# A change to a kernel

A Trainium2 kernel in Tile for eight cores. Each change is traced through the code before it is run; then its result is given, and at the end why.

## The inputs

From the reference program:

~~~python
kernel_name = 'mk_sandwich_d1_jaxref_r4_20619d'
~~~

The reference program's inputs, by name, type and shape, before any split over the cores:

~~~text
L0_attn_hidden_states: bfloat16 [2, 2048, 256]
L0_attn_wq: bfloat16 [256, 1024]
L0_attn_wk: bfloat16 [256, 1024]
L0_attn_wv: bfloat16 [256, 1024]
L0_attn_wo: bfloat16 [1024, 256]
L0_attn_rel_bias: bfloat16 [32, 16]
L0_ffn_gate_w: bfloat16 [8, 256]
L0_ffn_gate_b: bfloat16 [8]
L0_ffn_expert_w: bfloat16 [8, 256, 256]
L0_ffn_expert_b: bfloat16 [8, 256]
~~~

## The kernel

This version passes the check below.

~~~python
import math
import numpy as np
from concourse import bass, mybir
from concourse.kernels.custom_comms.mesh import (
    tile_mesh_allgather_device,
    tile_mesh_alltoall_device,
)
from concourse.masks import make_identity
F32 = mybir.dt.float32
F16 = mybir.dt.float16
BF16 = mybir.dt.bfloat16
I32 = mybir.dt.int32
U32 = mybir.dt.uint32
ACT = mybir.ActivationFunctionType
ALU = mybir.AluOpType
GROUPS = [list(range(8))]
EPS = 1e-5
def input_shard_spec():
    return {}
def _bucket(rel):
    nb = 16
    out = np.where(rel > 0, nb, 0)
    rp = np.abs(rel)
    safe = np.maximum(rp, 1).astype(np.float32)
    large = 8 + (
        np.log(safe / np.float32(8)) / np.float32(math.log(16.0)) * np.float32(8)
    ).astype(np.int32)
    large = np.minimum(large, 15)
    return out + np.where(rp < 8, rp, large)
def _onehot():
    rel = 255 - np.arange(512)
    m = np.zeros((32, 513), np.float32)
    m[_bucket(rel), np.arange(512)] = 1.0
    m[31, 512] = 1.0
    m[15, :] -= 1.0
    return m
def kernel(tc, ins, outs):
    nc = tc.nc
    x = ins["L0_attn_hidden_states"]
    wq, wk, wv, wo = (ins["L0_attn_" + n] for n in ("wq", "wk", "wv", "wo"))
    relb = ins["L0_attn_rel_bias"]
    gate_w, gate_b = ins["L0_ffn_gate_w"], ins["L0_ffn_gate_b"]
    ew, eb = ins["L0_ffn_expert_w"], ins["L0_ffn_expert_b"]
    out = outs[0]
    x_flat = x.rearrange("b s d -> (b s) d")
    out_flat = out.rearrange("b s d -> (b s) d")
    onehot = nc.inline_tensor(_onehot().astype(mybir.dt.np(BF16)), name="onehot_c")
    scratch = nc.dram_tensor("bias_scratch", [2, 512], BF16)
    pid = nc.sync.partition_id()
    from contextlib import ExitStack
    with ExitStack() as st:
        const = st.enter_context(tc.tile_pool(name="const", bufs=1))
        work = st.enter_context(tc.tile_pool(name="work", bufs=2))
        ptp = st.enter_context(tc.tile_pool(name="ptp", bufs=16))
        PS = bass.MemoryType.PSUM
        ps_acc = st.enter_context(tc.tile_pool(name="ps_acc", bufs=1, space=PS))
        ps_m = st.enter_context(tc.tile_pool(name="ps_m", bufs=2, space=PS))
        scores_pool = ExitStack()
        ps_s = scores_pool.enter_context(tc.tile_pool(name="ps_s", bufs=2, space=PS))
        ET = mybir.EngineType
        st.enter_context(
            tc.manual_schedule(engines={ET.PE, ET.Activation, ET.DVE, ET.SP, ET.Pool})
        )
        x_own = const.tile([128, 4, 256], BF16, name="x_own")
        def load_own(s):
            nc.sync.dma_start(
                out=x_own[:, s, :], in_=x_flat[bass.ds(pid * 128 + s * 1024, 128), :]
            )
        w_s = {}
        def load_w(n, w):
            t = const.tile([128, 2, 128], BF16, name="w_" + n)
            nc.sync.dma_start(
                out=t[:],
                in_=w[:, bass.ds(pid * 128, 128)].rearrange("(k p) f -> p k f", p=128),
            )
            w_s[n] = t
        load_own(0)
        load_own(1)
        rb = const.tile([32, 2], BF16, name="rb")
        nc.sync.dma_start(out=rb[:], in_=relb[:, bass.ds(pid * 2, 2)])
        load_w("k", wk)
        load_w("q", wq)
        load_w("v", wv)
        load_own(2)
        load_own(3)
        oh = const.tile([32, 513], BF16, name="oh")
        nc.scalar.dma_start(out=oh[:], in_=onehot[:, :])
        wz = const.tile([128, 512], BF16, name="wz")
        nc.vector.memset(wz[:], 0.0)
        eps_t = const.tile([128, 1], F32, name="eps_t")
        nc.vector.memset(eps_t[:], EPS)
        ident = const.tile([128, 128], F16, name="ident")
        make_identity(nc, ident[:])
        jflip = const.tile([128, 128], BF16, name="jflip")
        nc.gpsimd.memset(jflip[:], 0.0)
        nc.gpsimd.affine_select(
            out=jflip[:], in_=jflip[:], compare_op=ALU.not_equal, fill=1.0,
            base=-127, pattern=[[1, 128]], channel_multiplier=1,
        )
        identb = const.tile([128, 128], BF16, name="identb")
        nc.vector.tensor_copy(identb[:], ident[:])
        ones_f = const.tile([128, 1], F32, name="ones_f")
        nc.vector.memset(ones_f[:], 1.0)
        ones_h = const.tile([128, 1], F16, name="ones_h")
        nc.vector.memset(ones_h[:], 1.0)
        eb_s = const.tile([128, 8 * 256], BF16, name="eb_s")
        row0 = const.tile([128, 128], BF16, name="row0")
        wo_s = const.tile([128, 8, 256], BF16, name="wo_s")
        ew_s = const.tile([128, 8, 2, 256], BF16, name="ew_s")
        gw_s = const.tile([8, 256], BF16, name="gw_s")
        gb_s = const.tile([128, 8], BF16, name="gb_s")
        def late_loads():
            nc.sync.dma_start(out=wo_s[:], in_=wo.rearrange("(r p) d -> p r d", p=128))
            nc.sync.dma_start(
                out=ew_s[:], in_=ew.rearrange("e (h p) d -> p e h d", p=128)
            )
            nc.sync.dma_start(out=gw_s[:], in_=gate_w[:, :])
            nc.sync.dma_start(out=gb_s[:], in_=gate_b[None, :].to_broadcast([128, 8]))
            nc.gpsimd.memset(eb_s[:], 0.0)
            nc.sync.dma_start(
                out=eb_s[0:1, :], in_=eb.rearrange("e o -> (e o)")[None, :]
            )
            nc.gpsimd.memset(row0[:], 0.0)
            nc.gpsimd.memset(row0[0:1, :], 1.0)
        def rsqrt_act(dst, var):
            sd = work.tile([128, 1], F32, name="rs_sd")
            nc.scalar.activation(sd[:], var, ACT.Sqrt, bias=eps_t[:])
            nc.vector.reciprocal(dst, sd[:])
        def rsqrt_seed(dst, var, eps=EPS):
            v = work.tile([128, 1], F32, name="rs_v")
            h = work.tile([128, 1], F32, name="rs_h")
            nc.vector.tensor_scalar(v[:], var, eps, None, ALU.add)
            nc.vector.tensor_scalar(
                dst.bitcast(I32), v[:].bitcast(I32), -0.5, float(0x5F3759DF), ALU.mult, ALU.add
            )
            nc.vector.tensor_scalar(h[:], v[:], -0.5, None, ALU.mult)
            return h
        def rsqrt_newton(dst, h):
            t = work.tile([128, 1], F32, name="rs_t")
            for _ in range(3):
                nc.vector.scalar_tensor_tensor(
                    t[:], dst, h[:, 0:1], dst, ALU.mult, ALU.mult
                )
                nc.vector.scalar_tensor_tensor(dst, t[:], 1.5, dst, ALU.add, ALU.mult)
                yield
        def ln_stats(src, tag):
            stt = work.tile([128, 6], F32, name="l_st" + tag)
            mv = work.tile([128, 2], F32, name="l_mv" + tag)
            rs = work.tile([128, 1], F32, name="l_rs" + tag)
            nc.vector.bn_stats(stt[:], src)
            nc.vector.bn_aggr(mv[:], stt[:])
            return mv, rs
        def ln_apply(dst, src, mv, rs):
            nc.vector.tensor_scalar(
                dst, src, mv[:, 0:1], rs[:], ALU.subtract, ALU.mult
            )
        c_far = const.tile([128, 2], F32, name="c_far")
        et = const.tile([128, 2, 384], BF16, name="et")
        hk = const.tile([128, 2, 384], BF16, name="hk")
        def bias_table_a():
            pb = ps_acc.tile([128, 512], F32, name="acc0")
            nc.tensor.matmul(pb[0:2, :], rb[:], oh[:, 0:512], start=True, stop=True)
            eb2 = const.tile([2, 512], BF16, name="eb2")
            nc.scalar.activation(eb2[:], pb[0:2, :], ACT.Exp)
            nc.sync.dma_start(out=scratch[:, :], in_=eb2[:])
            for h in range(2):
                base = scratch[h, 0:384]
                ap = bass.AP(tensor=base.tensor, offset=base.offset, ap=[[1, 128], [1, 384]])
                nc.sync.dma_start(out=hk[:, h, :], in_=ap)
            pc = ps_m.tile([128, 256], F32, name="misc")
            for h in range(2):
                nc.tensor.matmul(
                    pc[:, h : h + 1], rb[:, h : h + 1].to_broadcast([32, 128]),
                    oh[:, 512:513], start=True, stop=True,
                )
            nc.scalar.activation(c_far[:], pc[:, 0:2], ACT.Exp)
        def bias_table_b():
            for h in range(2):
                pf = ps_acc.tile([128, 512], F32, name=f"acc{h}")
                nc.tensor.matmul(pf[:, 0:384], jflip[:], hk[:, h, :], start=True, stop=True)
                nc.vector.tensor_copy(et[:, h, :], pf[:, 0:384])
        xs = [const.tile([128, 2, 128], F16, name=f"xs{s}") for s in range(4)]
        xall = [const.tile([128, 8, 256], F16, name=f"xall{s}") for s in range(4)]
        stats = {}
        def tok_stats(s):
            stats[s] = ln_stats(x_own[:, s, :], f"x{s}")
        def tok_rs(s):
            mv, rs = stats[s]
            rsqrt_act(rs[:], mv[:, 1:2])
        xns = {}
        def tok_norm(s):
            mv, rs = stats[s]
            xns[s] = work.tile([128, 256], F16, name="p_xn")
            ln_apply(xns[s][:], x_own[:, s, :], mv, rs)
        def tok_send(s):
            pt = ps_m.tile([128, 2, 128], F16, name="misc")
            for k in range(2):
                nc.tensor.transpose(
                    pt[:, k, :], xns[s][:, k * 128 : (k + 1) * 128], ident[:]
                )
            nc.vector.tensor_copy(xs[s][:], pt[:])
            tile_mesh_allgather_device(
                tc, xall[s][:], xs[s][:].rearrange("p k t -> p (k t)"),
                "R P F -> S P R F", replica_groups=GROUPS,
            )
        def tok_background(s):
            tok_stats(s)
            yield
            mv, rs = stats[s]
            h = rsqrt_seed(rs[:], mv[:, 1:2])
            yield
            yield from rsqrt_newton(rs[:], h)
            tok_norm(s)
            yield
            yield
            yield from take()
            tok_send(s)
        def warm(n, dst=None):
            if dst is None:
                dst = ps_s.tile([128, 2, 512], F32, name="S")[:, 0, :]
            for _ in range(n):
                nc.tensor.matmul(dst, wz[:, 0:128], wz[:], start=True, stop=True)
        KT, QT, VL, VR = {}, {}, {}, {}
        for b in range(2):
            KT[b] = const.tile([128, 2048], F16, name=f"kt_{b}")
            QT[b] = const.tile([128, 2048], F16, name=f"qt_{b}")
            VL[b] = const.tile([128, 16, 2, 65], BF16, name=f"vl_{b}")
            VR[b] = const.tile([128, 16, 2, 65], BF16, name=f"vr_{b}")
            nc.gpsimd.memset(VL[b][:, :, :, 64:65], 1.0)
        def xslice(s, j):
            return xall[s][:, 2 * j : 2 * j + 2, :].rearrange(
                "p r (k t) -> p r k t", k=2
            )
        later = []
        room = [True]
        def take():
            while not room[0]:
                yield
            room[0] = False
        def proj(n, s, j, eng=None):
            b, o = s // 2, (s % 2) * 1024 + j * 256
            dst = (KT if n == "k" else QT)[b][:, o : o + 256]
            pp = ps_m.tile([128, 256], F32, name="misc")
            for k in range(2):
                nc.tensor.matmul(
                    pp[:], w_s[n][:, k, :], xslice(s, j)[:, :, k, :],
                    start=k == 0, stop=k == 1,
                )
            if eng is nc.scalar:
                nc.scalar.copy(dst, pp[:])
            else:
                later.append(lambda: nc.vector.tensor_copy(dst, pp[:]))
        def proj_v(s, j):
            b, t0 = s // 2, (s % 2) * 8 + j * 2
            pv = ps_m.tile([128, 2, 128], F32, name="misc")
            for t in range(2):
                for k in range(2):
                    nc.tensor.matmul(
                        pv[:, t, :], xslice(s, j)[:, t, k, :], w_s["v"][:, k, :],
                        start=k == 0, stop=k == 1,
                    )
            def evac():
                nc.vector.tensor_copy(
                    VL[b][:, t0 : t0 + 2, :, 0:64],
                    pv[:].rearrange("p t (h d) -> p t h d", h=2),
                )
                for h in range(2):
                    nc.gpsimd.tensor_scalar(
                        VR[b][:, t0 : t0 + 2, h, :], VL[b][:, t0 : t0 + 2, h, :],
                        c_far[:, h : h + 1], 0.0, ALU.mult, ALU.add,
                    )
            later.append(evac)
        def flush():
            while later:
                later.pop(0)()
        rall = const.tile([128, 64], F32, name="rall")
        sends = [const.tile([128, 8, 128], BF16, name=f"send{s}") for s in range(4)]
        recvs = [const.tile([128, 8, 128], BF16, name=f"recv{s}") for s in range(4)]
        def scores(b, qc, kp):
            s = ps_s.tile([128, 2, 512], F32, name="S")
            for j in range(2):
                kt = kp * 2 + j
                for h in range(2):
                    r = slice(h * 64, h * 64 + 64)
                    nc.tensor.matmul(
                        s[:, h, j * 256 : (j + 1) * 256],
                        KT[b][r, kt * 128 : (kt + 1) * 128],
                        QT[b][r, qc * 256 : (qc + 1) * 256],
                        start=True, stop=True,
                    )
            return s
        def expo(s):
            p = ptp.tile([128, 2, 512], BF16, name="P")
            nc.scalar.activation(p[:], s[:], ACT.Exp)
            return p
        def band(qc, kp, p):
            for j in range(2):
                kt = kp * 2 + j
                blocks = [q for q in (2 * qc, 2 * qc + 1) if abs(q - kt) <= 1]
                if blocks:
                    lo = j * 256 + (blocks[0] - 2 * qc) * 128
                    w = 128 * len(blocks)
                    c0 = (blocks[0] - kt) * 128 + 128
                    nc.vector.tensor_tensor(
                        p[:, :, lo : lo + w], p[:, :, lo : lo + w], et[:, :, c0 : c0 + w],
                        ALU.mult,
                    )
        def av(b, qc, kp, p, accs, first, last):
            for j in range(2):
                kt = kp * 2 + j
                for h in range(2):
                    for qb in range(2):
                        V = VR if kt - (2 * qc + qb) >= 2 else VL
                        c = (h * 2 + qb) * 65
                        for half in range(2):
                            r = slice(half * 64, half * 64 + 64)
                            nc.tensor.matmul(
                                accs[half][:, c : c + 65],
                                p[r, h, j * 256 + qb * 128 : j * 256 + (qb + 1) * 128],
                                V[b][r, kt, h, :],
                                start=first and j == 0 and h == 0 and qb == 0,
                                stop=last and j == 1,
                                skip_group_check=True,
                            )
        def finish(b, qc, accs):
            tmp = work.tile([128, 260], F32, name="f_tmp")
            nc.vector.tensor_copy(tmp[:], accs[0][:, 0:260])
            sm = work.tile([128, 2, 2, 65], F32, name="f_sum")
            nc.vector.tensor_tensor(
                sm[:].rearrange("p h q d -> p (h q d)"), tmp[:], accs[1][:, 0:260], ALU.add
            )
            yield
            i = (b * 8 + qc) * 4
            r = rall[:, i : i + 4]
            nc.vector.reciprocal(r, sm[:, :, :, 64].rearrange("p h q -> p (h q)"))
            o = work.tile([128, 2, 2, 64], BF16, name="f_o")
            nc.vector.tensor_tensor(
                o[:].rearrange("p q h d -> p h q d"),
                sm[:, :, :, 0:64],
                r.rearrange("p (h q) -> p h q", h=2)[:, :, :, None].to_broadcast([128, 2, 2, 64]),
                ALU.mult,
            )
            yield
            yield
            yield from take()
            s = b * 2 + qc // 4
            pt = ps_m.tile([128, 256], BF16, name="misc")
            for qb in range(2):
                nc.tensor.transpose(
                    pt[:, qb * 128 : (qb + 1) * 128],
                    o[:, qb].rearrange("p h d -> p (h d)"),
                    identb[:],
                )
            if b * 8 + qc < 15:
                yield
            q8 = (qc % 4) * 2
            nc.vector.tensor_copy(
                sends[s][:, q8 : q8 + 2, :].rearrange("p r t -> p (r t)"), pt[:]
            )
            if qc % 4 == 3:
                tile_mesh_alltoall_device(
                    tc, recvs[s][:], sends[s][:], replica_groups=GROUPS
                )
        x1 = const.tile([128, 4, 256], F32, name="x1")
        x2T = const.tile([128, 4, 2, 128], F16, name="x2T")
        psums = const.tile([128, 4, 2], F32, name="psums")
        pall = [const.tile([128, 8, 2], F32, name=f"pall{b}") for b in range(2)]
        pmine = [const.tile([128, 2], F32, name=f"pmine{b}") for b in range(2)]
        def out_proj(s):
            po = ps_m.tile([128, 256], F32, name="misc")
            for r in range(8):
                nc.tensor.matmul(
                    po[:], recvs[s][:, r, :], wo_s[:, r, :], start=r == 0, stop=r == 7
                )
            return po
        def pool_tokens(s, xn):
            bank = ps_m.tile([128, 512], F16, name="misc")
            pt = bank[:, 0:256].rearrange("p (k t) -> p k t", k=2)
            pq = bank[:, 256:260].bitcast(F32)
            for k in range(2):
                nc.tensor.matmul(
                    pq[:, k : k + 1], xn[:, k * 128 : (k + 1) * 128], ones_h[:],
                    start=True, stop=True,
                )
            for k in range(2):
                nc.tensor.transpose(pt[:, k, :], xn[:, k * 128 : (k + 1) * 128], ident[:])
            return pq, pt
        def pool_share(s, pq, pt):
            b = s // 2
            if s % 2 == 0:
                nc.vector.tensor_copy(psums[:, s, :], pq)
            else:
                nc.vector.tensor_tensor(pmine[b][:], pq, psums[:, s - 1, :], ALU.add)
                tile_mesh_allgather_device(
                    tc, pall[b][:], pmine[b][:], "R P F -> S P R F", replica_groups=GROUPS
                )
            nc.vector.tensor_copy(x2T[:, s, :, :], pt)
        def residual(s, po, rs):
            nc.vector.scalar_tensor_tensor(
                x1[:, s, :], po[:], rs[:, 0:1], x_own[:, s, :], ALU.mult, ALU.add
            )
        def shift(s, mv, rs):
            c = work.tile([128, 1], F32, name="po_c")
            nc.vector.tensor_tensor(c[:], mv[:, 0:1], rs[:], ALU.mult)
            nc.vector.tensor_scalar(
                x1[:, s, :], x1[:, s, :], c[:, 0:1], None, ALU.subtract
            )
        def post(s):
            def rsq(mv, rs):
                h = rsqrt_seed(rs[:], mv[:, 1:2])
                yield
                yield from rsqrt_newton(rs[:], h)
            yield from take()
            pp = out_proj(s)
            yield
            po = work.tile([128, 256], F32, name="po_s")
            nc.vector.tensor_copy(po[:], pp[:])
            yield
            mva, rsa = ln_stats(po[:], "a")
            yield
            yield from rsq(mva, rsa)
            residual(s, po, rsa)
            yield
            mv, rs = ln_stats(x1[:, s, :], "b")
            yield
            yield from rsq(mv, rs)
            xn = work.tile([128, 256], F16, name="po_xn")
            ln_apply(xn[:], x1[:, s, :], mv, rs)
            yield
            yield
            yield from take()
            pq, pt = pool_tokens(s, xn)
            yield
            pool_share(s, pq, pt)
            yield
            shift(s, mva, rsa)
        ewT = const.tile([128, 2, 8 * 256], BF16, name="ewT")
        gwT = const.tile([128, 2, 8], F32, name="gwT")
        gbz = const.tile([128, 8], F32, name="gbz")
        def expert_prep(e):
            pt = ps_m.tile([128, 2, 256], BF16, name="misc")
            for k in range(2):
                for h in range(2):
                    nc.tensor.transpose(
                        pt[:, k, h * 128 : (h + 1) * 128],
                        ew_s[:, e, h, k * 128 : (k + 1) * 128],
                        identb[:],
                    )
            later.append(
                lambda: nc.vector.tensor_copy(ewT[:, :, e * 256 : (e + 1) * 256], pt[:])
            )
        def gate_prep():
            pt = ps_m.tile([128, 2, 8], BF16, name="misc")
            for k in range(2):
                nc.tensor.transpose(
                    pt[:, k, :], gw_s[:, k * 128 : (k + 1) * 128], identb[0:8, 0:8]
                )
            def evac():
                nc.vector.tensor_scalar(gwT[:], pt[:], 1.0 / 2048, None, ALU.mult)
                nc.vector.memset(gbz[:], 0.0)
                nc.vector.tensor_copy(gbz[0:1, :], gb_s[0:1, :])
            later.append(evac)
        idxs, dgap = {}, {}
        def gate_sums(b):
            ps = work.tile([128, 2], F32, name="g_ps")
            nc.vector.tensor_reduce(
                ps[:], pall[b][:].rearrange("p r k -> p k r"), mybir.AxisListType.X, ALU.add
            )
            return ps
        def gate_mm(ps):
            pg = ps_m.tile([128, 2, 8], F32, name="misc")
            nc.tensor.matmul(pg[0:1, 0, :], ones_f[:], gbz[:], start=True, stop=False)
            for k in range(2):
                nc.tensor.matmul(
                    pg[0:1, 0, :], ps[:, k : k + 1], gwT[:, k, :], start=False, stop=k == 1
                )
            for k in range(2):
                nc.tensor.matmul(
                    pg[:, 1, :], ps[:, k : k + 1].to_broadcast([128, 128]), gwT[:, k, :],
                    start=k == 0, stop=k == 1,
                )
            return pg
        def gate_top(b, pg):
            top1 = work.tile([1, 8], F32, name="g_top1")
            idx = const.tile([1, 8], U32, name=f"g_idx{b}")
            nc.vector.max(top1[:], pg[0:1, 0, :])
            nc.vector.max_index(idx[:], top1[:], pg[0:1, 0, :])
            idxs[b] = idx
            lg = work.tile([128, 8], F32, name="g_lg")
            nc.vector.tensor_tensor(lg[:], pg[:, 1, :], gb_s[:], ALU.add)
            top = const.tile([128, 8], F32, name=f"g_top{b}")
            nc.vector.max(top[:], lg[:])
            d = const.tile([128, 1], F32, name=f"g_d{b}")
            nc.vector.tensor_tensor(d[:], top[:, 0:1], top[:, 1:2], ALU.subtract)
            dgap[b] = d
        nratio, epsg = {}, {}
        def gate_values(b):
            th = work.tile([128, 1], F32, name="g_th")
            nc.scalar.activation(th[:], dgap[b][:], ACT.Tanh, scale=0.5)
            yield
            yield
            g = work.tile([128, 1], F32, name="g_g")
            nc.vector.tensor_scalar(g[:], th[:], 1.0, None, ALU.add)
            rg = work.tile([128, 1], F32, name="g_rg")
            nc.vector.reciprocal(rg[:], g[:])
            nratio[b] = const.tile([128, 1], F32, name=f"g_ratio{b}")
            epsg[b] = const.tile([128, 1], F32, name=f"g_eps{b}")
            nc.vector.scalar_tensor_tensor(
                nratio[b][:], th[:], -1.0, rg[:], ALU.add, ALU.mult
            )
            nc.vector.scalar_tensor_tensor(
                epsg[b][:], rg[:], 4 * EPS, rg[:], ALU.mult, ALU.mult
            )
        fin = [const.tile([128, 2, 256], BF16, name=f"fin{b}") for b in range(2)]
        fall = [const.tile([128, 8, 512], BF16, name="fall0")]
        fall += [const.tile([128, 8, 256], BF16, name=f"fall{s}") for s in (2, 3)]
        def load_experts(engines, b):
            return nc.values_load_multi_w_load_instructions(
                idxs[b][0:1, 0:2], engines=engines, min_val=0, max_val=7
            )[1]
        def expert_mm(dst, s, sl):
            for k in range(2):
                nc.tensor.matmul(
                    dst, x2T[:, s, k, :], ewT[:, k, sl], start=k == 0, stop=False
                )
            nc.tensor.matmul(dst, row0[:], eb_s[:, sl], start=False, stop=True)
        hid = const.tile([128, 2, 2, 256], F32, name="hid")
        def hidden0():
            es = load_experts([ET.PE], 0)
            for s in range(2):
                for j in range(2):
                    yield from take()
                    ph = ps_m.tile([128, 256], F32, name="misc")
                    expert_mm(ph[:], s, bass.ds(es[j] * 256, 256))
                    yield
                    nc.vector.tensor_copy(hid[:, s, j, :], ph[:])
                    yield
        dummy = const.tile([128, 1], F32, name="dummy")
        def preload(func):
            nc.scalar.activation(dummy[:], ones_f[:], func)
        ge0 = const.tile([128, 2, 2, 256], F32, name="ge0")
        ge2 = const.tile([128, 8, 256], F32, name="ge2")
        ge3 = const.tile([128, 2, 256], F32, name="ge3")
        y = const.tile([128, 4, 256], F32, name="y")
        ymv = const.tile([128, 4, 2], F32, name="ymv")
        yrs = const.tile([128, 4], F32, name="yrs")
        def mix(s, ga, gb):
            nc.vector.scalar_tensor_tensor(
                y[:, s, :], gb, nratio[s // 2][:, 0:1], ga, ALU.mult, ALU.subtract
            )
        def mix_stats(s):
            stt = work.tile([128, 6], F32, name="y_st")
            nc.vector.bn_stats(stt[:], y[:, s, :])
            nc.vector.bn_aggr(ymv[:, s, :], stt[:])
        def out_row(s, eng):
            b = s // 2
            if eng is nc.gpsimd:
                nb = work.tile([128, 1], F32, name="y_nb")
                eng.tensor_tensor(nb[:], ymv[:, s, 0:1], yrs[:, s : s + 1], ALU.mult)
                eng.tensor_scalar(nb[:], nb[:], -1.0, 0.0, ALU.mult, ALU.add)
                eng.tensor_scalar(
                    y[:, s, :], y[:, s, :], yrs[:, s : s + 1], nb[:], ALU.mult, ALU.add
                )
            else:
                eng.tensor_scalar(
                    y[:, s, :], y[:, s, :], ymv[:, s, 0:1], yrs[:, s : s + 1],
                    ALU.subtract, ALU.mult,
                )
            eng.tensor_tensor(fin[b][:, s % 2, :], x1[:, s, :], y[:, s, :], ALU.subtract)
        def store(s, src):
            nc.sync.dma_start(
                out=out_flat[s * 1024 : (s + 1) * 1024, :].rearrange(
                    "(r p) d -> p r d", p=128
                ),
                in_=src,
            )
        warm(8)
        tok_stats(0)
        tok_rs(0)
        tok_norm(0)
        tok_stats(1)
        tok_send(0)
        warm(3)
        tok_rs(1)
        tok_norm(1)
        tok_send(1)
        bias_table_a()
        proj("k", 0, 0, nc.scalar)
        proj("q", 0, 0)
        flush()
        proj("k", 0, 1, nc.scalar)
        before = {
            0: [("k", 0, 2)], 1: [("k", 0, 3)], 2: [("q", 0, 1)],
            5: [("k", 1, 0)], 6: [("k", 1, 1)], 7: [("k", 1, 2)], 8: [("k", 1, 3)],
        }
        after = {}
        def put(i, f):
            after.setdefault(i, []).append(f)
        for i, j in enumerate((1, 2, 3, 4)):
            put(j, lambda i=i: proj_v(0, i))
        for j in range(4):
            put(8 + j, lambda j=j: proj_v(1, j))
        put(17, gate_prep)
        for n, i in enumerate((13, 20, 25, 32, 40, 48)):
            put(i, lambda n=n: proj("q", (n + 2) // 4, (n + 2) % 4))
        proj_list = [lambda: proj("q", 2, 0)]
        for s in (2, 3):
            for j in range(4):
                proj_list.append(lambda s=s, j=j: proj("k", s, j))
                proj_list.append(lambda s=s, j=j: proj_v(s, j))
        for n, f in enumerate(proj_list):
            put(27 + 2 * n, f)
        for n in range(7):
            put(67 + 7 * n, lambda n=n: proj("q", 2 + (n + 1) // 4, (n + 1) % 4))
        for e in range(8):
            put(62 + 2 * e, lambda e=e: expert_prep(e))
        order = [(0, q, k) for h in range(2) for q in range(2) for k in range(4 * h, 4 * h + 4)]
        order += [(0, q, k) for q in range(2, 8) for k in range(8)]
        order += [(1, q, k) for q in range(7) for k in range(8)]
        order += [(1, 7, k) for k in range(7, -1, -1)]
        av_order = [(0, q, k) for q in range(2) for k in range(8)] + order[16:]
        where = {o: i for i, o in enumerate(order)}
        P = {}
        bg, bands, fill = [], [], []
        na = 0
        hold = 5
        accs = None
        def chunk_done(b, qc, accs):
            yield from finish(b, qc, accs)
            s = b * 2 + qc // 4
            if qc % 4 == 3 and s < 3:
                for _ in range(8):
                    yield
                yield from post(s)
                if s == 1:
                    for _ in range(8):
                        yield
                    ps = gate_sums(0)
                    yield
                    yield
                    yield from take()
                    pg = gate_mm(ps)
                    yield
                    gate_top(0, pg)
                    yield
                    yield
                    yield from gate_values(0)
                    yield
                    yield from hidden0()
        def do_av():
            nonlocal na, accs
            b, qc, kp = av_order[na]
            if na % 8 == 0:
                accs = [ps_acc.tile([128, 512], F32, name=f"acc{i}") for i in range(2)]
            av(b, qc, kp, P.pop((b, qc, kp)), accs, na % 8 == 0, na % 8 == 7)
            na += 1
            return chunk_done(b, qc, accs) if na % 8 == 0 else None
        N = len(order)
        S = {0: scores(*order[0])}
        for i in range(N):
            while i >= 4 and bands:
                band(*bands.pop(0))
            flush()
            room[0] = True
            for a in before.get(i, ()):
                proj(*a)
                room[0] = False
            if i + 1 < N:
                S[i + 1] = scores(*order[i + 1])
            new = []
            if i >= hold:
                for _ in range(2):
                    if na < N and where[av_order[na]] <= i - (2 if i >= 24 else 5):
                        g = do_av()
                        if g:
                            new.append(g)
                            hold = i + 2
                            break
            b, qc, kp = order[i]
            P[order[i]] = p = expo(S.pop(i))
            bands.append((qc, kp, p))
            bg = [g for g in bg if next(g, StopIteration) is not StopIteration]
            bg = new + bg
            fill += after.get(i, ())
            while fill and (room[0] or i < 13):
                room[0] = False
                fill.pop(0)()
            if i == 3:
                bias_table_b()
            if i == 12:
                late_loads()
            if i == 14:
                bg.append(tok_background(2))
            if i == 19:
                bg.append(tok_background(3))
        for g in bg:
            for _ in g:
                pass
        while bands:
            band(*bands.pop(0))
        while na < N:
            g = do_av()
        def experts_mm(h, s, es, e0=0):
            for e in es:
                expert_mm(h[:, e - e0, :], s, slice(e * 256, (e + 1) * 256))
        preload(ACT.Gelu)
        for s in range(2):
            nc.scalar.activation(ge0[:, s], hid[:, s], ACT.Gelu)
        for i in range(2):
            h2 = ps_s.tile([128, 2, 512], F32, name="S")
            h2 = h2[:].rearrange("p a (e o) -> p (a e) o", o=256)
            experts_mm(h2, 2, range(4 * i, 4 * i + 4), 4 * i)
            for j in (0, 2):
                nc.scalar.activation(
                    ge2[:, 4 * i + j : 4 * i + j + 2, :], h2[:, j : j + 2, :], ACT.Gelu
                )
            if i == 0:
                for _ in g:
                    pass
        preload(ACT.Sqrt)
        scores_pool.close()
        ps_t = st.enter_context(tc.tile_pool(name="ps_t", bufs=1, space=PS))
        h3 = ps_t.tile([128, 8, 256], F32, name="h")
        for s in range(2):
            mix(s, ge0[:, s, 0, :], ge0[:, s, 1, :])
        for s in range(2):
            mix_stats(s)
        ysd = work.tile([128, 2], F32, name="y_sd")
        nc.scalar.activation(ysd[:], ymv[:, 0:2, 1], ACT.Sqrt, bias=epsg[0][:])
        po = out_proj(3)
        warm(10, ps_acc.tile([128, 512], F32, name="acc0")[:])
        mva, rsa = ln_stats(po[:], "a")
        rsqrt_act(rsa[:], mva[:, 1:2])
        residual(3, po, rsa)
        nc.vector.reciprocal(yrs[:, 0:2], ysd[:])
        mv, rs = ln_stats(x1[:, 3, :], "b")
        rsqrt_act(rs[:], mv[:, 1:2])
        preload(ACT.Gelu)
        xn = work.tile([128, 256], F16, name="po_xn")
        ln_apply(xn[:], x1[:, 3, :], mv, rs)
        for s in range(2):
            out_row(s, nc.gpsimd)
        pool_share(3, *pool_tokens(3, xn))
        shift(3, mva, rsa)
        tile_mesh_allgather_device(
            tc, fall[0][:], fin[0][:].rearrange("p i d -> p (i d)"), "R P F -> S P R F",
            replica_groups=GROUPS,
        )
        for s in range(2):
            store(s, fall[0][:, :, s * 256 : (s + 1) * 256])
        experts_mm(h3, 3, range(2))
        pg = gate_mm(gate_sums(1))
        experts_mm(h3, 3, range(2, 8))
        gate_top(1, pg)
        es = load_experts([ET.Activation, ET.DVE], 1)
        for _ in gate_values(1):
            pass
        h3f = h3[:].rearrange("p e o -> p (e o)")
        ge2f = ge2[:].rearrange("p e o -> p (e o)")
        for j in range(2):
            nc.scalar.activation(
                ge3[:, j, :], h3f[:, bass.ds(es[j] * 256, 256)], ACT.Gelu
            )
        preload(ACT.Sqrt)
        mix(2, ge2f[:, bass.ds(es[0] * 256, 256)], ge2f[:, bass.ds(es[1] * 256, 256)])
        mix_stats(2)
        mix(3, ge3[:, 0, :], ge3[:, 1, :])
        mix_stats(3)
        ysd = work.tile([128, 2], F32, name="y_sd")
        nc.scalar.activation(ysd[:], ymv[:, 2:4, 1], ACT.Sqrt, bias=epsg[1][:])
        nc.vector.reciprocal(yrs[:, 2:4], ysd[:])
        out_row(2, nc.vector)
        out_row(3, nc.vector)
        outs_t = [fall[1][:], fall[2][:]]
        with tc.collective(replica_groups=GROUPS, shared_outs=outs_t, sems=2) as cc:
            incs = [
                cc.remote_dma_broadcast_einops(
                    outs_t[i], fin[1][:, i, :], remote_sem=cc.sems[i],
                    repeat="R P F -> S P R F",
                )
                for i in range(2)
            ]
            for i in range(2):
                cc.wait_inc(cc.sems[i], incs[i], acquire=[outs_t[i]])
        for i in range(2):
            store(2 + i, fall[1 + i][:])
~~~

## The check

Each version is built for the chip and then run in the instruction-level simulator with its race detector on. The run must end, and the outputs must be finite and agree with the reference within bounds. A version can fail by a data race, a semaphore race, a deadlock, NaN or inf, wrong values, a read of memory that it has not written, or a refusal by the build. The simulator fills memory that was never written with NaN and refuses most reads of bytes that still belong to an earlier tile. Tile gives a tile its slot at its first write; tiles of one tag take their slots in the order in which the code first writes them, while other ready work may be reordered; a deadlock over slots is found when the kernel is built.

## Change 1, to the kernel above

~~~diff
--- before.py
+++ after.py
@@ -621,9 +621,9 @@
         av_order = [(0, q, k) for q in range(2) for k in range(8)] + order[16:]
         where = {o: i for i, o in enumerate(order)}
         P = {}
-        bg, bands, fill = [], [], []
+        bg, bands, fill, new = [], [], [], []
         na = 0
-        hold = 5
+        hold = 7
         accs = None
         def chunk_done(b, qc, accs):
             yield from finish(b, qc, accs)
@@ -658,7 +658,16 @@
         N = len(order)
         S = {0: scores(*order[0])}
         for i in range(N):
-            while i >= 4 and bands:
+            if new:
+                next(new[0])
+                bg = new + bg
+                new = []
+            if i < 14:
+                flush()
+                for _ in range(2 if i >= 4 else 0):
+                    if bands:
+                        band(*bands.pop(0))
+            while i >= 14 and bands:
                 band(*bands.pop(0))
             flush()
             room[0] = True
@@ -667,11 +676,12 @@
                 room[0] = False
             if i + 1 < N:
                 S[i + 1] = scores(*order[i + 1])
-            new = []
             if i >= hold:
                 for _ in range(2):
                     if na < N and where[av_order[na]] <= i - (2 if i >= 24 else 5):
                         g = do_av()
+                        if _:
+                            room[0] = False
                         if g:
                             new.append(g)
                             hold = i + 2
@@ -680,7 +690,6 @@
             P[order[i]] = p = expo(S.pop(i))
             bands.append((qc, kp, p))
             bg = [g for g in bg if next(g, StopIteration) is not StopIteration]
-            bg = new + bg
             fill += after.get(i, ())
             while fill and (room[0] or i < 13):
                 room[0] = False
@@ -728,7 +737,7 @@
         ysd = work.tile([128, 2], F32, name="y_sd")
         nc.scalar.activation(ysd[:], ymv[:, 0:2, 1], ACT.Sqrt, bias=epsg[0][:])
         po = out_proj(3)
-        warm(10, ps_acc.tile([128, 512], F32, name="acc0")[:])
+        warm(14, ps_acc.tile([128, 512], F32, name="acc0")[:])
         mva, rsa = ln_stats(po[:], "a")
         rsqrt_act(rsa[:], mva[:, 1:2])
         residual(3, po, rsa)
@@ -738,10 +747,9 @@
         preload(ACT.Gelu)
         xn = work.tile([128, 256], F16, name="po_xn")
         ln_apply(xn[:], x1[:, 3, :], mv, rs)
-        for s in range(2):
-            out_row(s, nc.gpsimd)
+        out_row(0, nc.gpsimd)
         pool_share(3, *pool_tokens(3, xn))
-        shift(3, mva, rsa)
+        out_row(1, nc.vector)
         tile_mesh_allgather_device(
             tc, fall[0][:], fin[0][:].rearrange("p i d -> p (i d)"), "R P F -> S P R F",
             replica_groups=GROUPS,
@@ -766,6 +774,7 @@
         mix_stats(2)
         mix(3, ge3[:, 0, :], ge3[:, 1, :])
         mix_stats(3)
+        shift(3, mva, rsa)
         ysd = work.tile([128, 2], F32, name="y_sd")
         nc.scalar.activation(ysd[:], ymv[:, 2:4, 1], ACT.Sqrt, bias=epsg[1][:])
         nc.vector.reciprocal(yrs[:, 2:4], ysd[:])
~~~

### Trace

**Step 1. The hunks in order.**
- `new` is initialised before the loop, and `hold` goes from 5 to 7. This moves the first `do_av`.
- The loop head runs `next(new[0])` and prepends `new` to `bg`. For `i < 14` it flushes first and pops at most two bands. This touches accs (`acc0`, `acc1`), `et`, P tiles and the evacuations of `misc`.
- - The unconditional `new = []` inside the loop is gone. A second `do_av` in one trip now sets `room[0] = False`, which touches who may write a `misc` tile.
- `bg = new + bg` after the bg step is gone.
- `warm(10` becomes `warm(14`, on an `acc0` tile.
- `out_row(1)` moves to VectorE, after `pool_share(3)`. `shift(3)` moves after `mix_stats(3)`. These touch `x1`, `y`, `fin[0]`.

**Step 2. When do the avs run?** `where` of av_order 0-3 is 0-3, of 4-7 is 8-11, of 8-11 is 4-7, of 12-15 is 12-15. Below i=24 the lag is 5.
- i=7: limit 2, av0 and av1. i=8: limit 3, av2 and av3. i=9 to 12: av4 needs 8, so nothing.
- i=13: av4. i=14: av5. i=15: av6. i=16: limit 11, av7; chunk 0 ends and `hold` = 18.
- i=17: none. i=18: limit 13, av8 and av9. i=19: av10 and av11. i=20: limit 15, av12 and av13. i=21: av14 and av15; chunk 1 ends, `hold` = 23.
- i=22: none. i=23 to 26: two each; chunk 2 ends at 26. i=28 and 29: two each. From i=33 on, chunks end at 8m+1 and a double trip falls at 8m+3.

**Step 3. Is every band applied before its av?** Bands 0-3 wait at i=4. i=4 pops 0 and 1, i=5 pops 2 and 3, i=6 pops 4 and 5, i=7 pops 6, and later ones pop a trip after their push. av0 and av1 come at i=7, av2 and av3 at i=8. `et` is written by `bias_table_b()` at the end of i=3. The two-per-trip limit therefore leaves no av ahead of its band.

**Step 4. Are accs read before they are rewritten?** Chunk 0 ends at i=16. `next(new[0])` at the head of i=17 traces the tmp copy and the sum. The next `ps_acc.tile` comes at i=18. Closed by `hold = i + 2`. A generator made at i=127 would be dropped, but the last completion inside the loop is at i=121.

**Step 5. Who gets room after i=13?** Fill runs under `while fill and (room[0] or i < 13)`, so from i=13 on it needs `room[0]`. The new lines are `if _: room[0] = False`, traced before both the bg step and the fill.
- i=13: `put(13)` is `proj("q", 0, 2)`. One av only, no taker in bg, so it is issued at 13, flushed at 14, and used by `scores(*order[16])` at 15. In time.
- i=17: no av, so `gate_prep` gets the trip.
- i=18, 19, 20, 21: a second av in each, so `room[0]` is False in all four.

**Step 6. Does `proj("q", 0, 3)` still come before its reader?** In `enumerate((13, 20, 25, ...))`, n=1 gives `(3)//4 = 0`, `3 % 4 = 3`, at trip 20. It enters `fill` at i=20. Rooms are False at 20 and 21. At i=22 no av runs and room starts True, but bg steps first.

The chunk 0 generator has this history:
- Head of i=17: tmp and sum. bg of i=17: reciprocal and `o`, first of the two yields.
- i=18: second yield.
- i=19, 20, 21: in `take()`, room False, so it yields.
- i=22: `take()` finds room True, sets it False, and the transposes are issued.

So at i=22 the fill loop sees `room[0]` False and i ≥ 13, and `proj("q", 0, 3)` stays queued.

**Step 7. What reads its columns?** `o = (0 % 2)*1024 + 3*256 = 768`, so this projection writes `QT[0][:, 768:1024]`. order[24] is `(0, 3, 0)`. At i=23, `if i + 1 < N: S[i + 1] = scores(*order[i + 1])` reads `QT[b][r, qc*256 : (qc+1)*256]` with qc=3, which is 768:1024. Is there another writer? `before` holds `("q", 0, 1)` only, the prologue does `proj("q", 0, 0)`, and the put at 13 does j=2. None covers j=3. The flush at the head of i=23 has nothing for it.

The matmul therefore reads columns of `QT[0]` that no instruction has written. The tile itself has its slot from the copy of j=0, so this is not a slot problem. The schedule is manual on all five engines, and a dependency follows trace order, so the later copy is ordered behind this read and cannot help it.

**Step 8. How long does it stay late?** i=23 to 26 are double trips. At i=27 chunk 1's `take()` wins, 28 and 29 are double, i=30 goes to chunk 2, and `tok_background(2)` and `(3)` take 31 and 32. The fill gets its first trip at i=33. All eight score tiles of qc=3, traced at i=23 to 30, read unwritten columns. `q(1, 0)`, due before i=31 for order[32], is also still queued behind it. The fault is repeated and does not depend on timing.

**Step 9. What does the read give?** `QT` is a const tile with one slot, and those bytes were never any other tile's. The simulator fills them with NaN. The product goes to PSUM as NaN, `expo` carries it to P, av sums it, and attention output of qc=3 is NaN. No refusal over an earlier tile applies here.

**Step 10. The tail, briefly.** `warm(14` writes a whole bank from `wz`, as ten did. `out_row(1, nc.vector)` uses SBUF operands starting at partition 0, so the VectorE hang over inputs in different quadrants that the Trainium skill describes on its VectorE page does not arise. It reads `yrs[:, 1]`, written by the reciprocal before, and writes `fin[0][:, 1]` before the allgather. `shift(3)` still precedes `out_row(3)`, the reader of `x1[:, 3]`. Its `mva` and `rsa` come from work tags with suffix "a", and no new tile of those tags is written in between. These places hold.

**Step 11. Weighing.** The certain fault met first is the score matmul at i=23, which reads `QT[0][:, 768:1024]` ten trips before its projection is issued. No race or slot cycle was found ahead of it. The forecast is failure with NaN arising in the scores; a report worded as a read of unwritten memory is the nearest alternative.

Verdict before the run: it produces NaN or inf (chance of passing: 4 in 100).

### Result

The version read memory that it had not written, or went out of bounds.

~~~text
concourse.bass_interp.WorkerFailure: Worker process crashed during simulation: 1 (exit code 1), 2 (exit code 1), 3 (exit code 1), 4 (exit code 1), 5 (exit code 1), 6 (exit code 1), 7 (exit code 1), 8 (exit code 1)
Worker 1 raised RuntimeError: Attempt to read data for sbuf tensor qt_0_169 (id: 37) accessed memory that's uninitialized
(The other workers' errors are in this exception's `raised`, and on stderr.)
~~~

## Trying a fix

Steps 6 to 8 found this fault. Worker 1's `qt_0_169` (id: 37) is `QT[0]`, named `qt_0`; the uninitialized bytes are columns 768:1024, read at i=23. All 8 workers crashed. `if _:` closes trips 18 to 21 and later early ones; the repair tried here reopens them.

~~~diff
--- before.py
+++ after.py
@@ -681,5 +681,5 @@
                     if na < N and where[av_order[na]] <= i - (2 if i >= 24 else 5):
                         g = do_av()
-                        if _:
+                        if _ and i >= 33:
                             room[0] = False
                         if g:
~~~

Chunk 0 now takes room at 19, q(0,3) is issued at 20 and q(1,0) at 25, before their reads at 23 and 31. Later double trips at 35, 43, 51 and 59 stay closed; proj_v(3,3) slips to 62, before its av, and q(2,1) to 69, before the read at 71. No taker waits at 127. A hidden fault in the moved tail lines is the remaining risk. Chance of passing: 87 in 100.

The patched version passed the check.

The run confirms that reopening the trips before 33 cures the fault: the late projections precede their readers. The patched version was not run on a chip. The guard adds no order; it gives up the room charge on the double trips from 18 to 29 and keeps it at 35 and after. Earlier `put` trips for those projections, such as 14 and 15, are another place to mend, untested. The moved tail lines passed along with the rest, not alone.

## Why change 1 failed

A dependency follows trace order, so a copy traced later cannot feed an earlier matmul; each queued projection has to be issued in an earlier trip, and its copy flushed, before the matmul that reads it is traced; the flush at the head of the reader's own trip is still in time. In the first kernel a double `do_av()` cost no room: chunk 0 took trip 20 and `proj("q", 0, 3)` had 21.

A chip would be harmed (not run): the matmul would use whatever bytes SBUF held, giving wrong scores for that chunk.

The trace in hindsight. The cause was right, but the kind of failure forecast was not: NaN was named, while the simulator refused the read. Step 7 decided it, resting on the rooms counted in steps 5 and 6; the recount agrees, including 33 − 23 = 10 trips.

Step 9 is false in "The product goes to PSUM as NaN" and in what follows from it, "carries it to P" and the NaN attention output: the run stopped at the read, so no NaN was shown to travel. Step 11's "failure with NaN arising in the scores" falls with it.

The first result alone did not settle the tail changes of step 10, since that run ended earlier; the patched version keeps them and passes.

To carry over. When a change takes slots from a shared per-trip budget, simulate the trips and compare each queued producer's real issue trip with the trip that traces its first reader. A matmul on columns never written is reported at the read itself here, before any NaN can spread.
